# A change to a kernel

A Trainium2 kernel in Tile for eight cores. Each change is traced through the code before it is run; then its result is given, and at the end why.

## The inputs

From the reference program:

~~~python
kernel_name = 'mk_conv_preact_d1_conv_nchw256_f8da57'
_drawn_inputs = setup_float32
def setup_float32(seed: int = 0):
    np.random.seed(seed)
    _w = jnp.asarray
    def _rec_inputs():
        import jax
        import jax.numpy as jnp
        _gk = jax.random.key(0)
        x = 7.22e-05 + 1 * jax.random.normal(jax.random.fold_in(_gk, 1), (8, 256, 64, 64), jnp.float32)
        return x
    x = _rec_inputs()
    def _L0_conv_setup():
        import jax, jax.numpy as jnp
        import numpy as np
        H = 8
        DK = 64
        L = 64
        BN_EPS = 1e-05
        def calc_reindexing_tensor(l, Lr):
            x = jnp.arange(l)[:, None, None]
            i = jnp.arange(l)[None, :, None]
            r = jnp.arange(-(Lr - 1), Lr)[None, None, :]
            return ((i - x == r) & (jnp.abs(i - x) <= Lr)).astype(jnp.float32)
        key = jax.random.key(0)
        ks = jax.random.split(key, 6)
        b, c, x, y = (8, 256, 64, 64)
        dim_hidden = H * DK
        return {'img': jax.random.normal(ks[0], (b, c, x, y), jnp.float32), 'w_qkv': jax.random.normal(ks[1], (dim_hidden * 3, c), jnp.float32) * 0.02, 'w_out': jax.random.normal(ks[2], (c, dim_hidden), jnp.float32) * 0.02, 'b_out': jnp.zeros((c,), jnp.float32), 'rel_rows': jax.random.normal(ks[3], (2 * L - 1, DK), jnp.float32), 'rel_columns': jax.random.normal(ks[4], (2 * L - 1, DK), jnp.float32), 'bn_gamma': jnp.ones((DK,), jnp.float32), 'bn_beta': jnp.zeros((DK,), jnp.float32)}
    _L0_conv_all = _L0_conv_setup()
    _L0_conv_in = {k: v for k, v in _L0_conv_all.items() if k in ('w_qkv', 'w_out', 'b_out', 'rel_rows', 'rel_columns', 'bn_gamma', 'bn_beta', )}
    del _L0_conv_all
    return {
        "x": x,
        "L0_conv_w_qkv": _L0_conv_in["w_qkv"],
        "L0_conv_w_out": _L0_conv_in["w_out"],
        "L0_conv_b_out": _L0_conv_in["b_out"],
        "L0_conv_rel_rows": _L0_conv_in["rel_rows"],
        "L0_conv_rel_columns": _L0_conv_in["rel_columns"],
        "L0_conv_bn_gamma": _L0_conv_in["bn_gamma"],
        "L0_conv_bn_beta": _L0_conv_in["bn_beta"],
    }
def setup_float32(seed=0):
    import zlib
    import numpy as np
    out = dict(_drawn_inputs(seed))
    spreads = {'L0_conv_b_out': (0.0, 0.8), 'L0_conv_bn_gamma': (1.0, 0.2), 'L0_conv_bn_beta': (0.0, 0.1)}
    factors = {}
    for name, (base, spread) in spreads.items():
        noise = np.random.default_rng([zlib.crc32(name.encode()), seed]).standard_normal(out[name].shape)
        drawn = base * np.exp(spread * noise) if base else spread * noise
        out[name] = jnp.asarray(drawn.astype(out[name].dtype))
    for name, factor in factors.items():
        out[name] = (out[name] * factor).astype(out[name].dtype)
    return out
def setup_inputs():
    return {k: jnp.asarray(v).astype(jnp.bfloat16) for k, v in setup_float32(0).items()}
~~~

## The kernel

This version passes the check below.

~~~python
from contextlib import ExitStack
import numpy as np
import concourse.bass as bass
from concourse import mybir
from concourse.libnrt import PhysicalAddress, logical_to_physical_core_id, get_dma_mask_from_physical
BF = mybir.dt.bfloat16
F32 = mybir.dt.float32
ACT = mybir.ActivationFunctionType
ALU = mybir.AluOpType
AX = mybir.AxisListType
ALL = [list(range(8))]
XC = 8
CH = [(0, 4), (4, 4)] + [(x0, 8) for x0 in range(8, 64, 8)]
def input_shard_spec():
    return {"x": (("core_a", "core_b", "hbm"), None, None, None)}
class Balance:
    def __init__(self, nc):
        self.nc = nc
        self.act = 0.0
        self.dve = 0.0
    def pick(self, cols, n=1):
        ca, cd = n * (0.833 * cols + 55), n * (1.042 * cols + 68)
        if self.act + ca <= self.dve + cd:
            self.act += ca
            return self.nc.scalar.copy
        self.dve += cd
        return self.nc.vector.tensor_copy
    def level(self):
        self.act = self.dve = 0.0
def root_of(arm):
    r = arm.logical % 8
    base = arm.logical - r
    root = PhysicalAddress.from_phys(logical_to_physical_core_id(base, arm.node_id_4), node_id=arm.node_id_4)
    mask = get_dma_mask_from_physical(arm.pa.phys, root.phys)
    tot = 0
    for rr in range(1, 8):
        sp = logical_to_physical_core_id(base + rr, arm.node_id_4)
        tot += bin(get_dma_mask_from_physical(sp, root.phys)).count("1")
    return r, root, mask, tot
def kernel(tc, ins, outs):
    nc = tc.nc
    E = mybir.EngineType
    x, out = ins["x"], outs[0]
    xv = x.rearrange("b (t p) h w -> p (b t) (h w)", p=128)
    ov = out.rearrange("b (t p) h w -> p b t (h w)", p=128)
    wqkv, wout = ins["L0_conv_w_qkv"], ins["L0_conv_w_out"]
    const_np = np.concatenate([
        np.eye(128, dtype=np.float32),
        np.kron(np.eye(16, dtype=np.float32), np.full((8, 8), 1.0 / 8, np.float32)),
        np.concatenate([np.eye(64, dtype=np.float32)] * 2, axis=0)], axis=1)
    const_d = nc.inline_tensor(const_np, name="const_c")
    with ExitStack() as es:
        P = es.enter_context(tc.sbuf_pool(name="persist", bufs=1))
        K3 = es.enter_context(tc.sbuf_pool(name="work", bufs=3))
        PS = es.enter_context(tc.tile_pool(name="ps", bufs=3, space=bass.MemoryType.PSUM))
        PA = es.enter_context(tc.tile_pool(name="pa", bufs=1, space=bass.MemoryType.PSUM))
        DR = es.enter_context(tc.tile_pool(name="dr", bufs=1, space=bass.MemoryType.DRAM))
        es.enter_context(tc.manual_schedule(engines={E.PE, E.Activation, E.DVE}))
        bal = Balance(nc)
        V, A, T, G = nc.vector, nc.scalar, nc.tensor, nc.gpsimd
        def ps2(dt=F32):
            if dt == F32:
                return PS.tile([128, 2, 512], F32, name="ps", tag="ps")
            return PS.tile([128, 2, 1024], dt, name="psb", tag="ps")
        wk_ = K3.tile([128, 4, 256], BF, name="wk_", tag="ek", bufs=2)
        wv_ = K3.tile([128, 4, 256], BF, name="wv_", tag="ek", bufs=2)
        wn = P.tile([128, 4, 256], BF, name="wn")
        const = P.tile([128, 320], F32, name="const")
        identf, grp, fold = const[:, 0:128], const[:, 128:256], const[:, 256:320]
        xs = P.tile([128, 2, 4096], BF, name="xs", tag="X")
        for lo, hi in ((0, 1024), (1024, 2048), (2048, 3072), (3072, 3584), (3584, 4096)):
            nc.sync.dma_start(out=xs[:, :, lo:hi], in_=xv[:, :, lo:hi])
        nc.sync.dma_start(out=const[:], in_=const_d[:])
        for i_, t_ in enumerate((wn, wk_, wv_)):
            nc.sync.dma_start(out=t_[:], in_=wqkv[i_ * 512:(i_ + 1) * 512, :].rearrange("(n p) c -> p n c", p=128))
        relr = P.tile([128, 2, 64], BF, name="relr")
        relc = P.tile([128, 2, 64], BF, name="relc")
        for d in range(2):
            G.dma_start(out=relr[:127, d], in_=ins["L0_conv_rel_rows"][:, :])
            G.dma_start(out=relc[:127, d], in_=ins["L0_conv_rel_columns"][:, :])
        bo = P.tile([128, 2], BF, name="bo")
        G.dma_start(out=bo[:], in_=ins["L0_conv_b_out"].rearrange("(t p) -> p t", p=128))
        won = P.tile([128, 2, 512], BF, name="won")
        G.dma_start(out=won[:], in_=wout.rearrange("(n p) c -> p n c", p=128))
        gb = P.tile([64, 2], BF, name="gb")
        G.dma_start(out=gb[:, 0:1], in_=ins["L0_conv_bn_gamma"].rearrange("(d o) -> d o", o=1))
        G.dma_start(out=gb[:, 1:2], in_=ins["L0_conv_bn_beta"].rearrange("(d o) -> d o", o=1))
        ones = P.tile([128, 128], F32, name="ones")
        V.memset(ones[:], 1.0)
        nh = P.tile([128, 2], F32, name="nh")
        V.memset(nh[:], -0.5)
        ph = P.tile([128, 2], F32, name="ph")
        V.memset(ph[:], 0.5)
        onesb = P.tile([128, 128], BF, name="onesb")
        V.memset(onesb[:], 1.0)
        rest = P.tile([128, 512], BF, name="rest", tag="g1")
        V.memset(rest[:], 0.0)
        warm = P.tile([1, 1], F32, name="warm")
        A.activation(out=warm[:], in_=ones[0:1, 0:1], func=ACT.Exp)
        ident = P.tile([128, 128], BF, name="ident")
        pw = PA.tile([128, 2, 512], F32, name="pw", tag="acc")
        for k in range(24):
            T.matmul(pw[:, k % 2], lhsT=onesb[:], rhs=rest[:], start=True, stop=True)
        xh = P.tile([128, 2, 4096], BF, name="xh")
        bst = P.tile([128, 2, 8, 6], F32, name="bst")
        sa = P.tile([128, 2, 3], F32, name="sa")
        def dstat(t, n, k):
            V.bn_stats(out=bst[:, t, n], in_=xs[:, t, k * 512:(k + 1) * 512])
        def astat(n, lo, hi):
            A.activation(out=xh[:, 1, lo:hi], in_=xs[:, 1, lo:hi], func=ACT.Identity, scale=1.0 / 4096, accum_out=sa[:, 0, n:n + 1])
            A.activation(out=xh[:, 1, lo:hi], in_=xs[:, 1, lo:hi], func=ACT.Square, scale=1.0 / 64, accum_out=sa[:, 1, n:n + 1])
        for k in (0, 1):
            dstat(0, k, k)
        for k in (0, 1):
            dstat(1, k, k)
        for k in (2, 3, 4, 5):
            dstat(0, k, k)
        astat(0, 1024, 2048)
        astat(1, 2048, 3072)
        astat(2, 3584, 4096)
        A.copy(out=ident[:], in_=identf)
        dstat(1, 2, 6)
        for k in (6, 7):
            dstat(0, k, k)
        wqT = P.tile([128, 2, 4, 2, 64], BF, name="wqT")
        ptq = ps2(BF)
        for kt in range(2):
            for n in range(4):
                T.transpose(out=ptq[:, kt, n * 128:(n + 1) * 128], in_=wn[:, n, kt * 128:(kt + 1) * 128], identity=ident[:])
        for kt in range(2):
            A.copy(out=wqT[:, kt].rearrange("p t u d -> p u t d"),
                   in_=ptq[:, kt, 0:512].rearrange("p (u t d) -> p u t d", u=2, t=4))
        mv = P.tile([128, 2, 2], F32, name="mv")
        V.bn_aggr(out=mv[:, 1], in_=bst[:, 1, 0:3].rearrange("p c s -> p (c s)"))
        V.bn_aggr(out=mv[:, 0], in_=bst[:, 0].rearrange("p c s -> p (c s)"))
        for t in (1, 0):
            V.scalar_tensor_tensor(out=mv[:, t, 1:2], in0=mv[:, t, 0:1], scalar=mv[:, t, 0:1], in1=mv[:, t, 1:2],
                                   op0=ALU.mult, op1=ALU.add)
        V.tensor_scalar(out=mv[:, 1], in0=mv[:, 1], scalar1=3.0 / 8, scalar2=None, op0=ALU.mult)
        pg = ps2()
        for n in range(3):
            T.matmul(pg[:, 0, 2:4], lhsT=grp, rhs=sa[:, :, n], start=(n == 0), stop=False)
        T.matmul(pg[:, 0, 2:4], lhsT=grp, rhs=mv[:, 1], start=False, stop=True)
        T.matmul(pg[:, 0, 0:2], lhsT=grp, rhs=mv[:, 0], start=True, stop=True)
        gm = P.tile([128, 2, 2], F32, name="gm")
        V.tensor_copy(out=gm[:].rearrange("p a b -> p (a b)"), in_=pg[:, 0, 0:4])
        gvar = P.tile([128, 2], F32, name="gvar")
        V.tensor_mul(out=gvar[:], in0=gm[:, :, 0], in1=gm[:, :, 0])
        V.tensor_sub(out=gvar[:], in0=gm[:, :, 1], in1=gvar[:])
        V.tensor_scalar(out=gvar[:], in0=gvar[:], scalar1=0.0, scalar2=1e-5, op0=ALU.max, op1=ALU.add)
        grs = P.tile([128, 2], F32, name="grs")
        G.tensor_tensor(out=grs[:], in0=gvar[:], in1=nh[:], op=ALU.pow)
        nmr = P.tile([128, 2], F32, name="nmr")
        V.scalar_tensor_tensor(out=nmr[:], in0=gm[:, :, 0], scalar=-1.0, in1=grs[:], op0=ALU.mult, op1=ALU.mult)
        def norm(eng, t, lo, hi):
            if eng is A:
                A.activation(out=xh[:, t, lo:hi], in_=xs[:, t, lo:hi], func=ACT.Identity, bias=nmr[:, t:t + 1], scale=grs[:, t:t + 1])
            else:
                V.tensor_scalar(out=xh[:, t, lo:hi], in0=xs[:, t, lo:hi], scalar1=grs[:, t:t + 1], scalar2=nmr[:, t:t + 1],
                                op0=ALU.mult, op1=ALU.add)
        norm(V, 0, 0, 512)
        norm(V, 1, 0, 512)
        norm(A, 1, 512, 1024)
        norm(V, 0, 512, 1024)
        norm(V, 0, 1024, 2048)
        norm(V, 1, 1024, 2048)
        norm(V, 0, 2048, 3072)
        norm(A, 1, 2048, 3072)
        norm(V, 0, 3072, 4096)
        norm(V, 1, 3072, 4096)
        gstd = P.tile([128, 2], F32, name="gstd")
        G.tensor_tensor(out=gstd[:], in0=gvar[:], in1=ph[:], op=ALU.pow)
        dstd = P.tile([128, 2, 256], F32, name="dstd")
        G.memset(dstd[:], 0.0)
        for t in range(2):
            G.tensor_scalar(out=dstd[:, t, t * 128:(t + 1) * 128], in0=identf, scalar1=gstd[:, t:t + 1], scalar2=None, op0=ALU.mult)
        bsum = P.tile([128, 2], F32, name="bsum")
        V.tensor_add(out=bsum[:], in0=bo[:], in1=gm[:, :, 0])
        xhy = P.tile([128, 2, 64, 64], BF, name="xhy", tag="X")
        wkvT = P.tile([128, 2, 1024], BF, name="wkvT")
        woT = P.tile([128, 4, 256], BF, name="woT")
        rT = P.tile([128, 128], BF, name="rT")
        cT_ = P.tile([128, 128], BF, name="cT_")
        q = P.tile([128, 4, 4096], BF, name="q", tag="q")
        def rel_T():
            pt = ps2(BF)
            T.transpose(out=pt[:, 0, 0:127], in_=relr[:127].rearrange("p a d -> p (a d)"), identity=ident[:127, :127])
            T.transpose(out=pt[:, 0, 128:255], in_=relc[:127].rearrange("p a d -> p (a d)"), identity=ident[:127, :127])
            V.tensor_copy(out=rT[:, 0:127], in_=pt[:, 0, 0:127])
            V.tensor_copy(out=cT_[:, 0:127], in_=pt[:, 0, 128:255])
        def wkv_T(kt):
            pt = PA.tile([128, 2, 1024], BF, name="ptw", tag="acc") if kt else ps2(BF)
            for n in range(8):
                T.transpose(out=pt[:, 0, n * 128:(n + 1) * 128],
                            in_=(wk_, wv_)[n // 4][:, n % 4, kt * 128:(kt + 1) * 128], identity=ident[:])
            A.copy(out=wkvT[:, kt], in_=pt[:, 0])
        def wo_T():
            pt = ps2(BF)
            for k in range(4):
                for o in range(2):
                    T.transpose(out=pt[:, 0, k * 256 + o * 128:k * 256 + (o + 1) * 128],
                                in_=won[:, o, k * 128:(k + 1) * 128], identity=ident[:])
            bal.pick(1024)(out=woT[:].rearrange("p k o -> p (k o)"), in_=pt[:, 0, :])
        def perm(c, t, eng):
            eng(out=xhy[:, t, c * 8:(c + 1) * 8], in_=xh[:, t].rearrange("p (i y) -> p y i", i=64)[:, c * 8:(c + 1) * 8])
        wkv_T(0)
        wkv_T(1)
        for c in range(2, 8):
            perm(c, 1, G.tensor_copy)
        for mc in range(8):
            for tp in range(2):
                pq = ps2()
                for t2 in range(2):
                    t = tp * 2 + t2
                    for kt in range(2):
                        T.matmul(pq[:, t2], lhsT=wqT[:, kt, t].rearrange("p u d -> p (u d)"),
                                 rhs=xh[:, kt, mc * 512:(mc + 1) * 512], start=(kt == 0), stop=(kt == 1))
                bal.pick(1024)(out=q[:, 2 * tp:2 * tp + 2, mc * 512:(mc + 1) * 512], in_=pq[:])
            if mc == 3:
                rel_T()
            if mc == 4:
                wo_T()
            perm(mc, 0, V.tensor_copy)
            if mc < 2:
                perm(mc, 1, A.copy)
        v = P.tile([128, 32, 4, 130], BF, name="v", tag="v")
        G.memset(v[:, :, :, 128:129], 1.0)
        Sx = P.tile([128, 32, 4, 2, 64], BF, name="Sx", tag="A")
        qv = q[:].rearrange("p t (x yp y2) -> p x y2 t yp", x=64, y2=2)
        bal.level()
        def vpart(jp):
            pv = PA.tile([128, 2, 512], F32, name="pv", tag="acc") if jp % 2 else ps2()
            for j2 in range(2):
                j = 2 * jp + j2
                for kt in range(2):
                    T.matmul(pv[:, j2], lhsT=xhy[:, kt, 2 * j:2 * j + 2].rearrange("p y i -> p (y i)"),
                             rhs=wkvT[:, kt, 512:1024], start=(kt == 0), stop=(kt == 1))
            bal.pick(1024)(out=v[:, 2 * jp:2 * jp + 2, :, 0:128], in_=pv[:].rearrange("p j (a e) -> p j a e", a=4))
        def sx(xq):
            pss = ps2()
            for x4 in range(4):
                xx = xq * 4 + x4
                for u in range(2):
                    for y2 in range(2):
                        T.matmul(pss[y2 * 64:(y2 + 1) * 64, u, x4 * 128:(x4 + 1) * 128],
                                 lhsT=rT[u * 64:(u + 1) * 64, 63 - xx:127 - xx],
                                 rhs=qv[u * 64:(u + 1) * 64, xx, y2], start=True, stop=True)
            ev = bal.pick(512, 2)
            for u in range(2):
                ev(out=Sx[:, :, :, u, xq * 4:(xq + 1) * 4].rearrange("p yp t x -> p t yp x"),
                   in_=pss[:, u].rearrange("p (x t yp) -> p t yp x", x=4, t=4))
        for jp in range(8):
            vpart(2 * jp)
            vpart(2 * jp + 1)
            sx(2 * jp)
            sx(2 * jp + 1)
        Yh = P.tile([128, 64, 258], BF, name="Yh", tag="B")
        G.memset(Yh[:, :, 0:1], 1.0)
        G.memset(Yh[:, :, 257:258], 1.0)
        spill = DR.tile([2, 64, 64, 256], BF, name="spill")
        gram = PA.tile([128, 2, 512], F32, name="gram", tag="acc")
        vv = v[:].rearrange("p j (u a) c -> p j u (a c)", u=2)
        bal.level()
        def yh(yp):
            py = ps2()
            for t in range(4):
                voff = (t // 2) * 130 + (t % 2) * 64
                for y2 in range(2):
                    h = slice(y2 * 64, (y2 + 1) * 64)
                    T.matmul(py[:, y2, t * 128:(t + 1) * 128], lhsT=Sx[h, yp, t].rearrange("p u x -> p (u x)"),
                             rhs=vv[h, yp, :, voff:voff + 64], start=True, stop=True)
            ev = bal.pick(512, 2)
            for u in range(2):
                h = slice(u * 64, (u + 1) * 64)
                ev(out=Yh[h, 2 * yp:2 * yp + 2, 1:257].rearrange("p y (t e) -> p y t e", t=4),
                   in_=py[h].rearrange("p y (t u e) -> p y t u e", t=4, u=2)[:, :, :, u, :])
            if yp % 4 == 3:
                for u in range(2):
                    y0 = 2 * (yp - 3)
                    nc.sync.dma_start(out=spill[u, y0:y0 + 8].rearrange("y x f -> x y f"),
                                      in_=Yh[u * 64:(u + 1) * 64, y0:y0 + 8, 1:257])
        def gr(yp):
            for y2 in range(2):
                y = 2 * yp + y2
                for a in range(2):
                    for u in range(2):
                        h = slice(u * 64, (u + 1) * 64)
                        T.matmul(gram[:, u, a * 129:(a + 1) * 129], lhsT=Yh[h, y, 1 + a * 128:129 + a * 128],
                                 rhs=Yh[h, y, a * 129:(a + 1) * 129],
                                 start=(y == 0 and a == 0), stop=(y == 63), skip_group_check=True)
        for yp in range(32 + 3):
            if yp < 32:
                yh(yp)
            if yp >= 3:
                gr(yp - 3)
        YT = P.tile([128, 64, 256], BF, name="YT", tag="A")
        for g in range(8):
            for u in range(2):
                nc.sync.dma_start(out=YT[u * 64:(u + 1) * 64, g * 8:(g + 1) * 8], in_=spill[u, :, g * 8:(g + 1) * 8])
        st = P.tile([128, 2, 2, 2], F32, name="st")
        junk = P.tile([128, 2, 128], F32, name="junk", tag="Uj")
        for a in range(2):
            g0 = 129 * a + (1 - a)
            V.tensor_copy(out=st[:, a, :, 0:1], in_=gram[:, :, 257 * a:257 * a + 1])
            V.tensor_tensor(out=junk[:], in0=gram[:, :, g0:g0 + 128], in1=const[:, 0:128].unsqueeze(1).to_broadcast([128, 2, 128]), op=ALU.mult)
            V.tensor_reduce(out=st[:, a, :, 1], in_=junk[:], axis=AX.X, op=ALU.add)
        xk = {}
        def kexp(jp, dg=None):
            pk = ps2()
            ek = K3.tile([128, 2, 512], BF, name="ek", tag="ek", bufs=2)
            for j2 in range(2):
                j = 2 * jp + j2
                for kt in range(2):
                    T.matmul(pk[:, j2], lhsT=xhy[:, kt, 2 * j:2 * j + 2].rearrange("p y i -> p (y i)"),
                             rhs=wkvT[:, kt, 0:512], start=(kt == 0), stop=(kt == 1 and dg is None))
                for i_ in range(0 if dg is None else 2):
                    T.matmul(pk[:, j2], lhsT=onesb[:], rhs=dg[:, i_].rearrange("p a d -> p (a d)"), start=False, stop=(i_ == 1))
            A.activation(out=ek[:], in_=pk[:], func=ACT.Exp)
            bal.act += 950
            xk[jp] = ek
        def cacc(jp):
            ek = xk.pop(jp)
            for j2 in range(2):
                j = 2 * jp + j2
                for p in range(4):
                    T.matmul(ctx[:, p // 2, (p % 2) * 256:(p % 2) * 256 + 129], lhsT=ek[:, j2, p * 128:(p + 1) * 128],
                             rhs=v[:, j, p, 0:129], start=(j == 0 and p % 2 == 0), stop=(j == 31),
                             skip_group_check=True)
        qx = q[:].rearrange("p t (x y) -> p y t x", x=64)
        def sy(half, yq):
            xsl = slice(half * 32, half * 32 + 32)
            pz = ps2()
            for b in range(2):
                for y4 in range(4):
                    y = yq * 8 + b * 4 + y4
                    for u in range(2):
                        h = slice(u * 64, (u + 1) * 64)
                        T.matmul(pz[h, b, y4 * 128:(y4 + 1) * 128], lhsT=cT_[h, 63 - y:127 - y],
                                 rhs=qx[h, y, :, xsl], start=True, stop=True)
            ev = bal.pick(512, 2)
            for b in range(2):
                y = yq * 8 + b * 4
                ev(out=Sy[:, :, xsl, y:y + 4], in_=pz[:, b].rearrange("p (y t x) -> p t x y", y=4, t=4))
        every = P.tile([64, 8, 2], F32, name="every")
        scol = P.tile([64, 2], F32, name="scol")
        def bn_send():
            pc = ps2()
            for a in range(2):
                for u in range(2):
                    T.matmul(pc[0:64, 0, 0:2], lhsT=fold, rhs=st[:, a, u], start=(a + u == 0), stop=(a + u == 2))
            V.tensor_copy(out=scol[:], in_=pc[0:64, 0, 0:2])
            with tc.collective(replica_groups=ALL, shared_outs=[every[:]], sems=1) as cc:
                cc.remote_dma_broadcast_einops(every[:], scol[:], remote_sem=cc.sems[0], repeat="R p f -> S p R f")
                cc.wait_inc(cc.sems[0], 16, acquire=[every[:]])
        acb = P.tile([128, 2, 4, 64], BF, name="acb")
        dac = P.tile([64, 2, 64], F32, name="dac")
        def bn_cols():
            me = P.tile([64, 2], F32, name="me")
            V.tensor_reduce(out=me[:], in_=every[:].rearrange("p r f -> p f r"), axis=AX.X, op=ALU.add)
            V.tensor_scalar(out=me[:], in0=me[:], scalar1=1.0 / (64 * 64 * 64), scalar2=None, op0=ALU.mult)
            bvar = P.tile([64, 1], F32, name="bvar")
            V.tensor_mul(out=bvar[:], in0=me[:, 0:1], in1=me[:, 0:1])
            V.tensor_sub(out=bvar[:], in0=me[:, 1:2], in1=bvar[:])
            V.tensor_scalar(out=bvar[:], in0=bvar[:], scalar1=0.0, scalar2=1e-5, op0=ALU.max, op1=ALU.add)
            brs = P.tile([64, 1], F32, name="brs")
            G.tensor_tensor(out=brs[:], in0=bvar[:], in1=nh[0:64, 0:1], op=ALU.pow)
            ac = P.tile([64, 2], F32, name="ac")
            V.tensor_mul(out=ac[:, 0:1], in0=brs[:], in1=gb[:, 0:1])
            V.tensor_mul(out=ac[:, 1:2], in0=me[:, 0:1], in1=ac[:, 0:1])
            V.tensor_sub(out=ac[:, 1:2], in0=gb[:, 1:2], in1=ac[:, 1:2])
            for i_ in range(2):
                V.tensor_scalar(out=dac[:, i_], in0=const[0:64, 0:64], scalar1=ac[:, i_:i_ + 1], scalar2=None, op0=ALU.mult)
        def bn_rows():
            pb = ps2()
            T.matmul(pb[:, 0, 0:128], lhsT=ones[0:64, :], rhs=dac[:].rearrange("p a e -> p (a e)"), start=True, stop=True)
            V.tensor_copy(out=acb[:], in_=pb[:, 0, 0:128].rearrange("p (a o e) -> p a o e", a=2, o=1).to_broadcast([128, 2, 4, 64]))
        ab = acb[:].rearrange("p a t e -> p a (t e)")
        def affine(k):
            xsl = slice(k * XC, (k + 1) * XC)
            V.tensor_tensor(out=YT[:, xsl], in0=YT[:, xsl], in1=ab[:, 0:1].to_broadcast([128, XC, 256]), op=ALU.mult)
            V.tensor_tensor(out=YT[:, xsl], in0=YT[:, xsl], in1=ab[:, 1:2].to_broadcast([128, XC, 256]), op=ALU.add)
            bal.dve += 2270
        rs = P.tile([128, 2, 2, 1], F32, name="rs")
        cbf = P.tile([128, 4, 128], BF, name="cbf")
        G.memset(cbf[:], 0.0)
        cT = P.tile([128, 4, 128], BF, name="cT", tag="g1")
        Mt = P.tile([128, 2, 256], BF, name="Mt")
        def m_norm():
            cv = ctx[:].rearrange("p a (b c) -> p a b c", b=2)
            V.reciprocal(out=rs[:], in_=cv[:, :, :, 128:129])
            for h2 in range(2):
                h = slice(h2 * 64, (h2 + 1) * 64)
                V.tensor_tensor(out=cbf[h].rearrange("p (a b) e -> p a b e", a=2)[:, :, :, h2 * 64:(h2 + 1) * 64],
                                in0=cv[h, :, :, h2 * 64:(h2 + 1) * 64],
                                in1=rs[h].to_broadcast([64, 2, 2, 64]), op=ALU.mult)
        def m_tr():
            pt = ps2(BF)
            for p in range(4):
                T.transpose(out=pt[:, 0, p * 128:(p + 1) * 128], in_=cbf[:, p], identity=ident[:])
            A.copy(out=cT[:].rearrange("p a b -> p (a b)"), in_=pt[:, 0, 0:512])
        def m_u():
            U = P.tile([128, 4, 256], BF, name="U", tag="Uj")
            pu = ps2()
            for p in range(4):
                T.matmul(pu[:, p // 2, (p % 2) * 256:(p % 2 + 1) * 256], lhsT=cT[:, p], rhs=woT[:, p], start=True, stop=True)
            A.copy(out=U[:].rearrange("p (a b) o -> p a (b o)", a=2), in_=pu[:])
            return U
        def m_m(U):
            pm = ps2()
            for kt in range(2):
                for p in range(4):
                    T.matmul(pm[:, kt, 0:256], lhsT=wn[:, p, kt * 128:(kt + 1) * 128], rhs=U[:, p], start=(p == 0), stop=(p == 3))
            V.tensor_tensor(out=Mt[:], in0=pm[:, :, 0:256], in1=dstd[:], op=ALU.add)
        rels = {}
        def rel_tile(k, xp, ev=None):
            x0, n = CH[k]
            if k not in rels:
                rels[k] = K3.tile([128, 4, 8, 64], BF, name="rel", bufs=2)
            rel = rels[k]
            pr = ps2()
            for x2 in range(2):
                xx = x0 + xp * 2 + x2
                for tp in range(2):
                    for u in range(2):
                        h = slice(u * 64, (u + 1) * 64)
                        T.matmul(pr[:, u, tp * 256 + x2 * 128: tp * 256 + (x2 + 1) * 128],
                                 lhsT=YT[h, xx, tp * 128:(tp + 1) * 128],
                                 rhs=Sy[h, 2 * tp:2 * tp + 2, xx, :], start=True, stop=True)
            ev = ev or bal.pick(512, 2)
            for t2 in range(2):
                h = slice(t2 * 64, (t2 + 1) * 64)
                ev(out=rel[h, :, xp * 2:xp * 2 + 2, :],
                   in_=pr[h].rearrange("p u (tp x t y) -> p (u tp) x t y", tp=2, x=2, t=2)[:, :, :, t2, :])
        good = P.tile([128, 2, 2, 2], F32, name="good")
        cnt = P.tile([1, 1], mybir.dt.int32, name="cnt")
        cntf = P.tile([1, 1], F32, name="cntf")
        def g_test():
            sums = ctx[:].rearrange("p a (b c) -> p a b c", b=2)[:, :, :, 128:129]
            V.tensor_scalar(out=good[:, 0].unsqueeze(3), in0=sums, scalar1=1e-20, scalar2=None, op0=ALU.is_ge)
            V.scalar_tensor_tensor(out=good[:, 1].unsqueeze(3), in0=sums, scalar=1e25, in1=good[:, 0].unsqueeze(3), op0=ALU.is_le, op1=ALU.mult)
        def g_count():
            pc = ps2()
            T.matmul(pc[0:1, 0, 0:4], lhsT=ones[:, 0:1], rhs=good[:, 1].rearrange("p a b -> p (a b)"), start=True, stop=True)
            V.tensor_reduce(out=cntf[:], in_=pc[0:1, 0, 0:4], axis=AX.X, op=ALU.add)
            V.tensor_copy(out=cnt[:], in_=cntf[:])
        def ctx_safe():
            mx = P.tile([128, 4, 8], F32, name="mx")
            for p in range(4):
                for m2 in range(4):
                    pk = ps2()
                    for b in range(2):
                        m0 = (2 * m2 + b) * 512
                        for kt in range(2):
                            T.matmul(pk[:, b], lhsT=wkvT[:, kt, p * 128:(p + 1) * 128], rhs=xh[:, kt, m0:m0 + 512],
                                     start=(kt == 0), stop=(kt == 1))
                    V.tensor_reduce(out=mx[:, p, 2 * m2:2 * m2 + 2], in_=pk[:], axis=AX.X, op=ALU.max)
            mrow = P.tile([128, 4], F32, name="mrow")
            V.tensor_reduce(out=mrow[:], in_=mx[:], axis=AX.X, op=ALU.max)
            hib = P.tile([128, 4], BF, name="hib")
            V.tensor_scalar(out=hib[:], in0=mrow[:], scalar1=-1.0, scalar2=None, op0=ALU.mult)
            hl = P.tile([128, 2, 4], F32, name="hl")
            V.tensor_copy(out=hl[:, 0], in_=hib[:])
            V.scalar_tensor_tensor(out=hl[:, 1], in0=mrow[:], scalar=-1.0, in1=hl[:, 0], op0=ALU.mult, op1=ALU.subtract)
            dg = P.tile([128, 2, 4, 128], BF, name="dg", tag="Uj")
            for i_ in range(2):
                for p in range(4):
                    V.tensor_scalar(out=dg[:, i_, p], in0=ident[:], scalar1=hl[:, i_, p:p + 1], scalar2=None, op0=ALU.mult)
            for jp in range(16):
                kexp(jp, dg)
                cacc(jp)
        bal.level()
        kexp(0)
        bn_send()
        ctx = PA.tile([128, 2, 512], F32, name="ctx", tag="acc")
        Sy = P.tile([128, 4, 64, 64], BF, name="Sy", tag="B")
        na = 0
        for jp in range(1, 16):
            kexp(jp)
            cacc(jp - 1)
            if jp == 4:
                bn_cols()
                bn_rows()
            if jp >= 5 and na < 8:
                affine(na)
                na += 1
            if jp % 3 == 2 and jp >= 5:
                sy(0, (jp - 5) // 3 * 2)
                sy(0, (jp - 5) // 3 * 2 + 1)
        cacc(15)
        m_norm()
        g_test()
        bal.level()
        rel_tile(0, 0, V.tensor_copy)
        m_tr()
        g_count()
        rel_tile(0, 1, V.tensor_copy)
        U = m_u()
        rel_tile(1, 0, V.tensor_copy)
        n_good = nc.values_load(cnt[:], engines=[E.PE, E.Activation, E.DVE], min_val=0, max_val=512)
        m_m(U)
        with tc.If(n_good < 512):
            ctx_safe()
            m_norm()
            m_tr()
            m_m(m_u())
        bal.level()
        todo = []
        def fill(n):
            for _ in range(min(n, len(todo))):
                todo.pop(0)()
        def out_part(gc, sem, slot, k, entry):
            x0, n = CH[k]
            w = n * 64
            c0 = x0 * 64
            rel = rels.pop(k)
            po = PA.tile([128, 2, 512], F32, name="po", tag="acc")
            per = -(-len(todo) // 2)
            for o in range(2):
                for kt in range(2):
                    T.matmul(po[:, o, 0:w], lhsT=Mt[:, kt, o * 128:(o + 1) * 128],
                             rhs=xh[:, kt, c0:c0 + w], start=(kt == 0), stop=False)
                for kk in range(4):
                    T.matmul(po[:, o, 0:w], lhsT=woT[:, kk, o * 128:(o + 1) * 128],
                             rhs=rel[:, kk, 0:n].rearrange("p x y -> p (x y)"), start=False, stop=(kk == 3))
                if o == 0:
                    fill(per)
            ob = K3.tile([128, 2, 512], BF, name="ob")
            obv = ob[:].rearrange("p t w -> p (t w)")[:, 0:2 * w].rearrange("p (t w) -> p t w", t=2)
            for o in range(2):
                A.activation(out=obv[:, o], in_=po[:, o, 0:w], func=ACT.Identity, bias=bsum[:, o:o + 1], scale=1.0)
            bal.act += 2 * (0.833 * w + 145)
            fill(len(todo))
            for arm in tc.SwitchCoreId([E.Pool, E.SP], n=128):
                r, root, mask, tot_ = root_of(arm)
                if r == 0:
                    if entry:
                        gc.wait_entry_barrier(synchronizes=entry)
                    nc.sync.dma_start(out=ov[:, 0, :, c0:c0 + w], in_=obv)
                    gc.wait_inc(sem, tot_, acquire=[slot])
                    nc.sync.dma_start(out=ov[:, 1:8, :, c0:c0 + w], in_=slot.rearrange("p s (t w) -> p s t w", t=2))
                else:
                    gc.remote_dma(slot[:, r - 1], obv.rearrange("p t w -> p (t w)"), remote_sem=sem,
                                  pid=root.pnc, routing_id=root.rid, dma_engine_mask=mask)
        def land(name, tag, n, w=512):
            t = P.tile([128, n, 7, 2 * w], BF, name=name, tag=tag)
            return t, [t[:, i] for i in range(n)]
        rounds = [[("landX", "X", 2, 256), ("landV", "v", 2, 512)], [("landQ", "q", 2, 512)],
                  [("landX", "X", 1, 512), ("landV", "v", 2, 512)]]
        left = [(k, xp) for k in range(1, len(CH)) for xp in range(CH[k][1] // 2)][1:]
        sy_left = [(1, yq) for yq in range(8)]
        k = 0
        for ri, rnd in enumerate(rounds):
            tiles, places = [], []
            for args in rnd:
                t, pl = land(*args)
                tiles.append(t[:])
                places += pl
            with tc.collective(replica_groups=ALL, shared_outs=tiles, sems=len(places), stream=ri) as gc:
                for n, slot in enumerate(places):
                    while left and left[0][0] == k + 1:
                        todo.append(lambda a=left.pop(0): rel_tile(*a))
                    for _ in range(2 if k < 4 else 0):
                        todo.append(lambda a=sy_left.pop(0): sy(*a))
                    out_part(gc, gc.sems[n], slot, k, None if n else tiles)
                    k += 1
~~~

## The check

Each version is built for the chip and then run in the instruction-level simulator with its race detector on. The run must end, and the outputs must be finite and agree with the reference within bounds. A version can fail by a data race, a semaphore race, a deadlock, NaN or inf, wrong values, a read of memory that it has not written, or a refusal by the build. The simulator fills memory that was never written with NaN and refuses most reads of bytes that still belong to an earlier tile. Tile gives a tile its slot at its first write; tiles of one tag take their slots in the order in which the code first writes them, while other ready work may be reordered; a deadlock over slots is found when the kernel is built.

## Change 1, to the kernel above

~~~diff
--- before.py
+++ after.py
@@ -10,7 +10,7 @@
 AX = mybir.AxisListType
 ALL = [list(range(8))]
 XC = 8
-CH = [(0, 4), (4, 4)] + [(x0, 8) for x0 in range(8, 64, 8)]
+CH = [(x0, 4) for x0 in range(0, 64, 4)]
 def input_shard_spec():
     return {"x": (("core_a", "core_b", "hbm"), None, None, None)}
 class Balance:
@@ -55,7 +55,7 @@
         PS = es.enter_context(tc.tile_pool(name="ps", bufs=3, space=bass.MemoryType.PSUM))
         PA = es.enter_context(tc.tile_pool(name="pa", bufs=1, space=bass.MemoryType.PSUM))
         DR = es.enter_context(tc.tile_pool(name="dr", bufs=1, space=bass.MemoryType.DRAM))
-        es.enter_context(tc.manual_schedule(engines={E.PE, E.Activation, E.DVE}))
+        es.enter_context(tc.manual_schedule(engines={E.PE, E.Activation, E.DVE, E.Pool}))
         bal = Balance(nc)
         V, A, T, G = nc.vector, nc.scalar, nc.tensor, nc.gpsimd
         def ps2(dt=F32):
@@ -99,7 +99,7 @@
         A.activation(out=warm[:], in_=ones[0:1, 0:1], func=ACT.Exp)
         ident = P.tile([128, 128], BF, name="ident")
         pw = PA.tile([128, 2, 512], F32, name="pw", tag="acc")
-        for k in range(24):
+        for k in range(34):
             T.matmul(pw[:, k % 2], lhsT=onesb[:], rhs=rest[:], start=True, stop=True)
         xh = P.tile([128, 2, 4096], BF, name="xh")
         bst = P.tile([128, 2, 8, 6], F32, name="bst")
@@ -122,14 +122,6 @@
         dstat(1, 2, 6)
         for k in (6, 7):
             dstat(0, k, k)
-        wqT = P.tile([128, 2, 4, 2, 64], BF, name="wqT")
-        ptq = ps2(BF)
-        for kt in range(2):
-            for n in range(4):
-                T.transpose(out=ptq[:, kt, n * 128:(n + 1) * 128], in_=wn[:, n, kt * 128:(kt + 1) * 128], identity=ident[:])
-        for kt in range(2):
-            A.copy(out=wqT[:, kt].rearrange("p t u d -> p u t d"),
-                   in_=ptq[:, kt, 0:512].rearrange("p (u t d) -> p u t d", u=2, t=4))
         mv = P.tile([128, 2, 2], F32, name="mv")
         V.bn_aggr(out=mv[:, 1], in_=bst[:, 1, 0:3].rearrange("p c s -> p (c s)"))
         V.bn_aggr(out=mv[:, 0], in_=bst[:, 0].rearrange("p c s -> p (c s)"))
@@ -142,6 +134,14 @@
             T.matmul(pg[:, 0, 2:4], lhsT=grp, rhs=sa[:, :, n], start=(n == 0), stop=False)
         T.matmul(pg[:, 0, 2:4], lhsT=grp, rhs=mv[:, 1], start=False, stop=True)
         T.matmul(pg[:, 0, 0:2], lhsT=grp, rhs=mv[:, 0], start=True, stop=True)
+        wqT = P.tile([128, 2, 4, 2, 64], BF, name="wqT")
+        ptq = ps2(BF)
+        for kt in range(2):
+            for n in range(4):
+                T.transpose(out=ptq[:, kt, n * 128:(n + 1) * 128], in_=wn[:, n, kt * 128:(kt + 1) * 128], identity=ident[:])
+        for kt in range(2):
+            A.copy(out=wqT[:, kt].rearrange("p t u d -> p u t d"),
+                   in_=ptq[:, kt, 0:512].rearrange("p (u t d) -> p u t d", u=2, t=4))
         gm = P.tile([128, 2, 2], F32, name="gm")
         V.tensor_copy(out=gm[:].rearrange("p a b -> p (a b)"), in_=pg[:, 0, 0:4])
         gvar = P.tile([128, 2], F32, name="gvar")
@@ -156,24 +156,18 @@
             if eng is A:
                 A.activation(out=xh[:, t, lo:hi], in_=xs[:, t, lo:hi], func=ACT.Identity, bias=nmr[:, t:t + 1], scale=grs[:, t:t + 1])
             else:
-                V.tensor_scalar(out=xh[:, t, lo:hi], in0=xs[:, t, lo:hi], scalar1=grs[:, t:t + 1], scalar2=nmr[:, t:t + 1],
-                                op0=ALU.mult, op1=ALU.add)
-        norm(V, 0, 0, 512)
-        norm(V, 1, 0, 512)
-        norm(A, 1, 512, 1024)
-        norm(V, 0, 512, 1024)
-        norm(V, 0, 1024, 2048)
-        norm(V, 1, 1024, 2048)
+                eng.tensor_scalar(out=xh[:, t, lo:hi], in0=xs[:, t, lo:hi], scalar1=grs[:, t:t + 1], scalar2=nmr[:, t:t + 1],
+                                  op0=ALU.mult, op1=ALU.add)
+        for t in range(2):
+            norm(V, t, 0, 512)
+        for t in range(2):
+            norm(V, t, 512, 1024)
+        for t in range(2):
+            norm(V, t, 1024, 2048)
         norm(V, 0, 2048, 3072)
         norm(A, 1, 2048, 3072)
-        norm(V, 0, 3072, 4096)
-        norm(V, 1, 3072, 4096)
-        gstd = P.tile([128, 2], F32, name="gstd")
-        G.tensor_tensor(out=gstd[:], in0=gvar[:], in1=ph[:], op=ALU.pow)
-        dstd = P.tile([128, 2, 256], F32, name="dstd")
-        G.memset(dstd[:], 0.0)
         for t in range(2):
-            G.tensor_scalar(out=dstd[:, t, t * 128:(t + 1) * 128], in0=identf, scalar1=gstd[:, t:t + 1], scalar2=None, op0=ALU.mult)
+            norm(G, t, 3072, 4096)
         bsum = P.tile([128, 2], F32, name="bsum")
         V.tensor_add(out=bsum[:], in0=bo[:], in1=gm[:, :, 0])
         xhy = P.tile([128, 2, 64, 64], BF, name="xhy", tag="X")
@@ -207,6 +201,12 @@
         wkv_T(1)
         for c in range(2, 8):
             perm(c, 1, G.tensor_copy)
+        gstd = P.tile([128, 2], F32, name="gstd")
+        G.tensor_tensor(out=gstd[:], in0=gvar[:], in1=ph[:], op=ALU.pow)
+        dstd = P.tile([128, 2, 256], F32, name="dstd")
+        G.memset(dstd[:], 0.0)
+        for t in range(2):
+            G.tensor_scalar(out=dstd[:, t, t * 128:(t + 1) * 128], in0=identf, scalar1=gstd[:, t:t + 1], scalar2=None, op0=ALU.mult)
         for mc in range(8):
             for tp in range(2):
                 pq = ps2()
@@ -327,7 +327,7 @@
                              rhs=v[:, j, p, 0:129], start=(j == 0 and p % 2 == 0), stop=(j == 31),
                              skip_group_check=True)
         qx = q[:].rearrange("p t (x y) -> p y t x", x=64)
-        def sy(half, yq):
+        def sy(half, yq, ev=None):
             xsl = slice(half * 32, half * 32 + 32)
             pz = ps2()
             for b in range(2):
@@ -337,7 +337,7 @@
                         h = slice(u * 64, (u + 1) * 64)
                         T.matmul(pz[h, b, y4 * 128:(y4 + 1) * 128], lhsT=cT_[h, 63 - y:127 - y],
                                  rhs=qx[h, y, :, xsl], start=True, stop=True)
-            ev = bal.pick(512, 2)
+            ev = ev or bal.pick(512, 2)
             for b in range(2):
                 y = yq * 8 + b * 4
                 ev(out=Sy[:, :, xsl, y:y + 4], in_=pz[:, b].rearrange("p (y t x) -> p t x y", y=4, t=4))
@@ -394,19 +394,19 @@
                                 in0=cv[h, :, :, h2 * 64:(h2 + 1) * 64],
                                 in1=rs[h].to_broadcast([64, 2, 2, 64]), op=ALU.mult)
         def m_tr():
-            pt = ps2(BF)
+            pt = PA.tile([128, 2, 1024], BF, name="ptm", tag="acc")
             for p in range(4):
                 T.transpose(out=pt[:, 0, p * 128:(p + 1) * 128], in_=cbf[:, p], identity=ident[:])
-            A.copy(out=cT[:].rearrange("p a b -> p (a b)"), in_=pt[:, 0, 0:512])
+            V.tensor_copy(out=cT[:].rearrange("p a b -> p (a b)"), in_=pt[:, 0, 0:512])
         def m_u():
             U = P.tile([128, 4, 256], BF, name="U", tag="Uj")
-            pu = ps2()
+            pu = PA.tile([128, 2, 512], F32, name="pu", tag="acc")
             for p in range(4):
                 T.matmul(pu[:, p // 2, (p % 2) * 256:(p % 2 + 1) * 256], lhsT=cT[:, p], rhs=woT[:, p], start=True, stop=True)
-            A.copy(out=U[:].rearrange("p (a b) o -> p a (b o)", a=2), in_=pu[:])
+            V.tensor_copy(out=U[:].rearrange("p (a b) o -> p a (b o)", a=2), in_=pu[:])
             return U
         def m_m(U):
-            pm = ps2()
+            pm = PA.tile([128, 2, 512], F32, name="pm", tag="acc")
             for kt in range(2):
                 for p in range(4):
                     T.matmul(pm[:, kt, 0:256], lhsT=wn[:, p, kt * 128:(kt + 1) * 128], rhs=U[:, p], start=(p == 0), stop=(p == 3))
@@ -477,7 +477,7 @@
         for jp in range(1, 16):
             kexp(jp)
             cacc(jp - 1)
-            if jp == 4:
+            if jp == 3:
                 bn_cols()
                 bn_rows()
             if jp >= 5 and na < 8:
@@ -486,18 +486,19 @@
             if jp % 3 == 2 and jp >= 5:
                 sy(0, (jp - 5) // 3 * 2)
                 sy(0, (jp - 5) // 3 * 2 + 1)
+        rel_tile(0, 0, A.copy)
         cacc(15)
         m_norm()
         g_test()
         bal.level()
-        rel_tile(0, 0, V.tensor_copy)
+        rel_tile(0, 1, A.copy)
         m_tr()
         g_count()
-        rel_tile(0, 1, V.tensor_copy)
-        U = m_u()
-        rel_tile(1, 0, V.tensor_copy)
+        sy(1, 0, A.copy)
+        m_u_ = m_u()
+        sy(1, 1, A.copy)
         n_good = nc.values_load(cnt[:], engines=[E.PE, E.Activation, E.DVE], min_val=0, max_val=512)
-        m_m(U)
+        m_m(m_u_)
         with tc.If(n_good < 512):
             ctx_safe()
             m_norm()
@@ -514,7 +515,6 @@
             c0 = x0 * 64
             rel = rels.pop(k)
             po = PA.tile([128, 2, 512], F32, name="po", tag="acc")
-            per = -(-len(todo) // 2)
             for o in range(2):
                 for kt in range(2):
                     T.matmul(po[:, o, 0:w], lhsT=Mt[:, kt, o * 128:(o + 1) * 128],
@@ -522,10 +522,8 @@
                 for kk in range(4):
                     T.matmul(po[:, o, 0:w], lhsT=woT[:, kk, o * 128:(o + 1) * 128],
                              rhs=rel[:, kk, 0:n].rearrange("p x y -> p (x y)"), start=False, stop=(kk == 3))
-                if o == 0:
-                    fill(per)
-            ob = K3.tile([128, 2, 512], BF, name="ob")
-            obv = ob[:].rearrange("p t w -> p (t w)")[:, 0:2 * w].rearrange("p (t w) -> p t w", t=2)
+            ob = K3.tile([128, 2, w], BF, name="ob", bufs=4)
+            obv = ob[:]
             for o in range(2):
                 A.activation(out=obv[:, o], in_=po[:, o, 0:w], func=ACT.Identity, bias=bsum[:, o:o + 1], scale=1.0)
             bal.act += 2 * (0.833 * w + 145)
@@ -541,13 +539,12 @@
                 else:
                     gc.remote_dma(slot[:, r - 1], obv.rearrange("p t w -> p (t w)"), remote_sem=sem,
                                   pid=root.pnc, routing_id=root.rid, dma_engine_mask=mask)
-        def land(name, tag, n, w=512):
+        def land(name, tag, n, w=256):
             t = P.tile([128, n, 7, 2 * w], BF, name=name, tag=tag)
             return t, [t[:, i] for i in range(n)]
-        rounds = [[("landX", "X", 2, 256), ("landV", "v", 2, 512)], [("landQ", "q", 2, 512)],
-                  [("landX", "X", 1, 512), ("landV", "v", 2, 512)]]
-        left = [(k, xp) for k in range(1, len(CH)) for xp in range(CH[k][1] // 2)][1:]
-        sy_left = [(1, yq) for yq in range(8)]
+        rounds = [[("landX", "X", 2), ("landV", "v", 4)], [("landQ", "q", 4)], [("landX", "X", 2), ("landV", "v", 4)]]
+        left = [(k, xp) for k in range(1, len(CH)) for xp in range(CH[k][1] // 2)]
+        sy_left = [(1, yq) for yq in range(2, 8)]
         k = 0
         for ri, rnd in enumerate(rounds):
             tiles, places = [], []
@@ -559,7 +556,7 @@
                 for n, slot in enumerate(places):
                     while left and left[0][0] == k + 1:
                         todo.append(lambda a=left.pop(0): rel_tile(*a))
-                    for _ in range(2 if k < 4 else 0):
+                    for _ in range(1 if k < 6 else 0):
                         todo.append(lambda a=sy_left.pop(0): sy(*a))
                     out_part(gc, gc.sems[n], slot, k, None if n else tiles)
                     k += 1
~~~

### Trace

1. The diff, in order.
 - `CH` becomes 16 chunks of 4 columns.
 - `manual_schedule` gains `E.Pool`.
 - The warm-up loop on `pw` runs 34 times.
 - The `wqT`/`ptq` block moves behind the `pg` matmuls (PSUM tag "ps").
 - `norm` uses `eng`. `norm(G, t, 3072, 4096)` is new, and columns 512:1024 of t=1 go to V.
 - `gstd`/`dstd` move behind the Pool `perm` calls.
 - `sy` takes `ev`.
 - `m_tr`, `m_u`, `m_m` take PSUM from `PA`, tag "acc", instead of `ps2`; two copies move from A to V.
 - `bn_cols`/`bn_rows` move to jp 3.
 - `rel_tile(0, 0)` moves before `cacc(15)`; `rel_tile(0, 1)` uses A; `sy(1, 0)` and `sy(1, 1)` replace `rel_tile(1, 0)`.
 - `out_part` drops the middle fill; `ob` is `[128, 2, w]` with 4 bufs.
 - `land` has w=256, `rounds` has 6+4+6 places, and `left` and `sy_left` change.

2. `CH`, `rounds` and `left`. Places: 2+4=6, then 4, then 2+4=6, total 16, which equals `len(CH)`. At k=0 `left` gives (1,0),(1,1); at k=7 it gives (8,0),(8,1); at k=15 it is empty. `out_part` pops `rels[k]`: k=0 comes from `rel_tile(0, 0)` and `rel_tile(0, 1)`, and k=15 was queued at k=14. Every chunk has n=4 and xp 0,1, so `rel[:, kk, 0:4]` is fully written. With w=256 a slot is 512 elements, equal to `obv` with 2*256. Closed by the counts.

3. Do the "rel" buffers (bufs=2) block? The tile for k+1 is first written in `fill(len(todo))` after the matmuls of k. The tile for k-1 was last read by the matmuls of k-1, which precede it on PE. Closed.

4. Is `Sy` half 1 complete before use? `sy(1,0)` and `sy(1,1)` come early, and `sy_left` holds yq 2..7, one each for k=0..5. The first half-1 column is x=32, chunk 8, whose `rel_tile` is queued at k=7. The half-0 calls fall at jp=5,8,11,14, yq 0..7, all before the moved `rel_tile(0, 0, A.copy)`. `affine` runs at jp 5..12 and covers all of `YT`. The last `sy` read of `q` is at k=5, and `landQ` begins at k=6. Closed.

5. Pool in program order. The sequence is `grs` pow, `norm(G, ...)`, six `perm(c, 1, G.tensor_copy)`, then `gstd`. The `perm` calls write `xhy` in tag "X", the slot of `xs`, whose last readers are the norms, all coded earlier. `dstd` is read only in `m_m`, much later. `norm(G)` reads `xs`, `grs`, `nmr` and writes `xh`, all SBUF, so the Trainium skill's bar on Pool access to PSUM is not touched. Do the norms cover everything? t=0: 0:512, 512:1024, 1024:2048, 2048:3072, 3072:4096; t=1 has the same ranges. Closed.

6. The `ptq` move. `pg` and `ptq` are separate "ps" tiles of three slots. `wqT` is written on A before the first q matmul in the code. `pg` keeps its matmul order: the group on columns 2:4 finishes before the `start=True` on 0:2, and the latter clears only bits. Closed.

7. `bn_cols` at jp 3. The `every` data arrives through the collective begun after `kexp(0)`, with `cc.wait_inc(cc.sems[0], 16, acquire=[every[:]])` coded before it. The first reader of `acb` is `affine` at jp 5. The earlier call only changes how long an engine waits. Closed.

8. Space. `ob` goes from 3*2048 to 4*1024 bytes per partition. `landV` is 4*7*512*2 = 28672 bytes, below `v` at 33280. `landX` is 2*7*512*2 = 14336, below `xs` at 16384. `landQ` is 28672, below `q` at 32768. No growth.

9. PSUM tag "acc", `PA` with `bufs=1`. The holder before `m_tr` is `ctx = PA.tile([128, 2, 512], F32, name="ctx", tag="acc")`, first written by `cacc(0)`. Each slot is [128, 2, 512] F32, two banks; "ps" has three such slots, so all eight banks are in use and there is no second place for "acc".
 The new line is `pt = PA.tile([128, 2, 1024], BF, name="ptm", tag="acc")`, whose first write is the first `T.transpose` in `m_tr`. Before it come `m_norm` and `g_test`, which read `ctx`. Is `ctx` finished there?

10. Later uses of `ctx`. Under `with tc.If(n_good < 512):` the code calls `ctx_safe()`, which ends with `kexp(jp, dg)` and `cacc(jp)` for jp 0..15. `cacc` does `T.matmul(ctx[:, p // 2, ...], ...)` on the same Python object, since `ctx` is assigned once and `ctx_safe` makes no new tile. Then `m_norm()` inside the If reads `cv = ctx[:]...`. The If body is traced and scheduled whatever `n_good` turns out to be at run time, so these are accessors of the one tile `ctx`.

11. What must happen before `ptm` gets the slot? A tile's release depends on all its accessors. The last accessors of `ctx` are V's `reciprocal` and `tensor_tensor` of the `m_norm` in the If, preceded by PE matmuls of `cacc` in the If. So the first transpose into `ptm` waits for work inside the If.

12. Can that work go first? PE is under `manual_schedule`, so it keeps code order: the main-path `m_tr` transposes stand before `g_count`'s matmul and before the If. The If also needs `n_good`, loaded from `cnt`, which `g_count` writes after a PE matmul standing behind the blocked transpose. The transpose waits for the release of `ctx`, the release waits for the If, and the If waits for PE to pass the transpose. That is a cycle.

13. Was this open in the earlier text? There `m_tr`, `m_u` and `m_m` took `ps2()`, and the next "acc" tile after `ctx` was `po` in `out_part`, coded after the If. `ctx` could then stay live through the fallback. The new `ptm` breaks exactly that; `pu` and `pm` on the main path would meet the same block after it.

14. Could the slot be handed over without waiting, so that `ctx` is written again over `ptm`? A tile is given its slot at its first write and is held until its release, so a second acquisition of `ctx` is not available. Were it otherwise, the If would write `ctx` into bytes of a released tile, also a failure, but the release rule comes first.

15. Weighing. Columns, chunks, `Sy`, landings and the Pool order close. The one fault is the "acc" slot, certain on every schedule because PE order is fixed and the tag has a single slot. It is met when the kernel is built, as a deadlock between the release of `ctx` and the first write of `ptm`, before any simulation. The forecast is a slot deadlock.

Verdict before the run: it deadlocks (chance of passing: 4 in 100).

### Result

The version deadlocked.

~~~text
concourse.bass_interp.DeadlockException: Deadlock detected!
Tile landX_2468 (needed by I-2471, InstRemoteDMABroadcastHostgenTriggerAnt from kernel.py::555) is waiting for a slot of tag 'X' of pool 'persist' (bufs=1); all of that tag's slots are held by xhy_252.
Tile landV_2469 (needed by I-2471, InstRemoteDMABroadcastHostgenTriggerAnt from kernel.py::555) is waiting for a slot of tag 'v' of pool 'persist' (bufs=1); all of that tag's slots are held by v_411.
Tile ptm_1947 (needed by I-1948, InstMatmult from kernel.py::399) is waiting for a slot of tag 'acc' of pool 'pa' (bufs=1); all of that tag's slots are held by ctx_1498.
If the tiles on a line above must be live at the same time, raise bufs= for their tag or give some of them another tag.
Core 0, ins I-1949, InstMatmult from kernel.py::399 deadlocked waiting for instruction I-1948, InstMatmult from kernel.py::399 to start in instruction I-1949
Core 0, ins I-1950, InstMatmult from kernel.py::399 deadlocked waiting for instruction I-1948, InstMatmult from kernel.py::399 to start in instruction I-1950
Core 0, ins I-1952, InstTensorCopy from kernel.py::400 deadlocked waiting for instruction I-1951, InstMatmult from kernel.py::399 to complete in instruction I-1952
Core 0, ins I-1952, InstTensorCopy from kernel.py::400 deadlocked waiting for instruction I-1948, InstMatmult from kernel.py::399 to complete in instruction I-1952
Core 0, ins I-1952, InstTensorCopy from kernel.py::400 deadlocked waiting for instruction I-1949, InstMatmult 
~~~

## Trying a fix

Steps 9 to 12 found this fault: ptm_1947 waits at I-1948 for tag 'acc' of 'pa' (bufs=1), held by ctx_1498, which the fallback still uses. The repair gives the fallback its own ctx; m_norm then reads the tile that cacc rewrote.

~~~diff
--- before.py
+++ after.py
@@ -445,4 +445,6 @@
             V.tensor_copy(out=cnt[:], in_=cntf[:])
         def ctx_safe():
+            nonlocal ctx
+            ctx = PA.tile([128, 2, 512], F32, name="ctx2", tag="acc")
             mx = P.tile([128, 4, 8], F32, name="mx")
             for p in range(4):
~~~

The first ctx now ends with m_norm and g_test, so ptm, pu and pm follow in code order, then ctx2 and its successors inside the If, then po. No PSUM is added. The fallback starts its sums afresh at j == 0. The new risk is an acc slot handed over inside a conditional, though ps tiles already do that; the Pool order, the 16 landings and their semaphores had not run before and may hide a second fault. Chance of passing: 77 in 100.

The patched version passed the check.

The pass confirms that ending the first `ctx` before the If removes the cycle, and that no second fault stops the check; the patched version was not run on a chip. The printed `landX` and `landV` waits needed no edit of their own: the fallback also reads `xhy` and `v`, so their slots were held behind the same cycle. The run does not show whether the fallback was taken, so its sums on the new tile are not proven. Returning `m_tr`, `m_u` and `m_m` to `ps2()` would be another place to mend.

## Why change 1 failed

The rule that decides the case comes from the language's slot rules: a tile keeps its slot until its last accessor is done, and accessors traced inside a conditional block count whether or not the block is taken at run time. Before the change these lines were protected because the three helpers took `ps2()`, and the next "acc" tile was `po`, coded after the fallback.

On a chip. The build stops while the instructions are being ordered, so no program exists and nothing reaches a chip.

The trace in hindsight. Steps 9 to 12 hold and decided the case. The counts recompute: 6+4+6=16 places against 16 chunks, six Pool `perm` calls, 28672 bytes for the four-slot `landV` against 33280 for `v`, eight banks from three "ps" slots and one "acc" slot of two banks each. Step 14 speculates about a handover that the builder does not make; nothing rests on it. The patched version keeps every hunk of the change and adds two lines, so its pass bears out steps 2 to 8 together in the simulator, though it tests none of those hunks alone.

To carry over. When a tile request moves to a tag with one slot, list every later use of the tile now holding it, including those in a conditional block coded further down, and check that each of them can finish without waiting for the new tile's first write or for anything ordered behind it.
